# A change to a kernel

A Trainium2 kernel in raw Bass. Each change is traced through the code before it is run; then its result is given, and at the end why.

## The inputs

The reference program's inputs, by name, type and shape:

~~~text
L0_attn_target: float32 [1, 2048, 128]
L0_attn_w_qkv: float32 [128, 384]
L0_attn_w_proj: float32 [128, 128]
L0_attn_b_proj: float32 [128]
L0_attn_ln_gamma: float32 [128]
L0_attn_ln_beta: float32 [128]
L0_ffn_cn_w1: float32 [128, 128]
L0_ffn_cn_b1: float32 [128]
L0_ffn_cn_w2: float32 [128, 64]
L0_ffn_cn_b2: float32 [64]
L0_ffn_cn_w3: float32 [64, 32]
L0_ffn_cn_b3: float32 [32]
L0_ffn_cn_w4: float32 [32, 1]
L0_ffn_cn_b4: float32 [1]
L0_ffn_gc_w1: float32 [128, 64]
L0_ffn_gc_b1: float32 [64]
L0_ffn_gc_w2: float32 [64, 32]
L0_ffn_gc_b2: float32 [32]
L0_ffn_gc_w3: float32 [32, 1]
L0_ffn_gc_b3: float32 [1]
L0_ffn_adaptive_range: float32 [1]
L1_attn_w_qkv: float32 [128, 384]
L1_attn_b_qkv: float32 [384]
L1_attn_a_q: float32 [8, 16]
L1_attn_b_q: float32 [16, 8]
L1_attn_a_v: float32 [8, 16]
L1_attn_b_v: float32 [16, 8]
L1_attn_w_proj: float32 [128, 128]
L1_attn_b_proj: float32 [128]
L1_ffn_router: float32 [128, 8]
L1_ffn_experts_gate: float32 [8, 128, 64]
L1_ffn_experts_up: float32 [8, 128, 64]
L1_ffn_experts_down: float32 [8, 64, 128]
L1_ffn_shared_gate: float32 [128, 128]
L1_ffn_shared_up: float32 [128, 128]
L1_ffn_shared_down: float32 [128, 128]
~~~

## The kernel

This version passes the check below. Parts that the changes do not touch are left out, as marked.

~~~python
import itertools
import math
import numpy as np
import concourse.bass as bass
from concourse import mybir
from contextlib import ExitStack
fp32 = mybir.dt.float32
bf16 = mybir.dt.bfloat16
ALU = mybir.AluOpType
ACT = mybir.ActivationFunctionType
AX = mybir.AxisListType
P = 128
N = 2048
CW = 512
NC = N // CW
TW = 128
NT = N // TW
TPC = CW // TW
# ... lines 19 to 22 left out
HEADS = 16
HD = P // HEADS
# ... lines 25 to 29 left out
HALF = 64
# ... lines 31 to 34 left out
SUB = HALF // HEADS
VC, VW = 32, 16
HALF_CW = CW // 2
TWO_ONES = float(np.array([0x3F803F80], np.uint32).view(np.float32)[0])
EXPERTS = 8
ED = 64
GROUPS = EXPERTS // 2 + 1
def chunk(t, c):
    return t[:, c * CW:(c + 1) * CW]
def tile(t, i):
    return t[:, i * TW:(i + 1) * TW]
class Names:
    def __init__(self, nc, stack, prefix):
        self.nc, self.stack, self.prefix = nc, stack, prefix
    def sem(self, name):
        return self.stack.enter_context(self.nc.semaphore(f"{self.prefix}_{name}"))
    def sb(self, name, shape, dt):
        return self.stack.enter_context(self.nc.sbuf_tensor(f"{self.prefix}_{name}", shape, dt))
    def dram(self, name, shape, dt):
        return self.nc.dram_tensor(f"{self.prefix}_{name}", shape, dt, kind="Internal").ap()
class Constants:
    EARLY = ("cn_w1", "cn_w2", "cn_w3", "cn_w4", "gc_w1", "gc_w2", "gc_w3", "cn_b1", "cn_b2", "cn_b3", "cn_b4",
             "gc_b1", "gc_b2", "gc_b3", "arange")
    LORA = ("aqT", "bq", "avT", "bv", "wqT1", "wvT1", "bq1", "bv1", "wproj1", "bproj1")
    LATE = ("wqkv0", "wproj0", "bproj0", "gamma", "beta", "wqkv1", "bk1", "router", "s_gate", "s_up", "s_down")
    def __init__(self, nc, n, dram, k):
        self.nc, self.dram, self.k = nc, dram, k
        for name in self.EARLY + self.LORA + self.LATE:
            k[name] = n.sb(name, list(dram[name].shape), fp32)
# ... lines 64 to 70 stand in the diff
        k["sign"] = n.sb("sign", [P, 1], fp32)
        k["ident"] = n.sb("ident", [P, P], fp32)
# ... lines 73 to 87 left out
        k["wl"] = {name: n.sb("wl" + name, [P, P], fp32) for name in "qv"}
        k["bias_q"], k["bias_v"], k["bias_o"] = (n.sb(name, [P, 1], fp32) for name in ("bias_q", "bias_v", "bias_o"))
# ... lines 90 to 96 stand in the diff
            sp.dma_start(chunk(k["x"], c), chunk(dram["x"], c)).then_inc(self.x_in[c], 16)
        for name in self.EARLY:
            sp.dma_start(k[name][:, :], dram[name]).then_inc(self.early_in, 16)
        for name in self.LORA:
# ... lines 101 to 107 left out
    def sp_halves(self, sp):
        k = self.k
        sp.wait_ge(self.made, self.IDENT_MADE)
# ... lines 111 to 113 left out
                    sp.dma_start(k[half][HALF * j:HALF * j + HALF, h, :], k[whole][HALF * h:HALF * h + HALF, -TW:])\
                        .then_inc(self.late_in, 16)
# ... lines 116 to 122 stand in the diff
        nc.vector.memset(k["max_ones"][:, :], 0.0)
        nc.vector.memset(k["var_of"][:, :, :], 0.0).then_inc(self.filled, 1)
# ... lines 125 to 130 left out
        dve.wait_ge(self.filled, 4)
        nc.vector.memset(k["v_op"][:, :, :, HD:HD + 1], 1.0).then_inc(self.filled, 1)
# ... lines 133 to 138 stand in the diff
        pool.memset(k["id32"][:, :], 0.0)
        pool.memset(k["mask_q"][:, :], 0.0)
# ... lines 141 to 146 stand in the diff
                           base=0, pattern=[[-1, P]], channel_multiplier=1)
        pool.affine_select(out=k["identb"][:, :], in_=k["identb"][:, :], compare_op=ALU.not_equal, fill=1.0,
                           base=0, pattern=[[-1, P]], channel_multiplier=1)
        pool.affine_select(out=k["mask_q"][:, TW:], in_=k["mask_q"][:, TW:], compare_op=ALU.is_ge, fill=MASK,
                           base=0, pattern=[[-1, TW]], channel_multiplier=1)
        pool.affine_select(out=k["id32"][:, :], in_=k["id32"][:, :], compare_op=ALU.not_equal, fill=1.0,
                           base=0, pattern=[[-1, 32]], channel_multiplier=1).then_inc(made, 1)
        for b in range(1, 4):
            pool.wait_ge(made, 2 + b)
            pool.affine_select(out=k["id32"][:, :], in_=k["id32"][:, :], compare_op=ALU.not_equal, fill=1.0,
                               base=-32 * b, pattern=[[-1, 32]], channel_multiplier=1).then_inc(made, 1)
        pool.memset(k["q_all"][:, :, :].bitcast(fp32), 0.0).then_inc(cleared, 1)
        pool.memset(k["k_all"][:, :, :].bitcast(fp32), 0.0).then_inc(cleared, 1)
        pool.wait_ge(made, 6)
        rows = k["id32"][:, :].rearrange("p (a j d) -> p a j d", a=2, j=2)
        for w, firsts in enumerate((Q_ROWS, K_ROWS)):
            for p, starts in firsts.items():
                for r in starts:
                    out = k["select"][:, w, p, :, :].rearrange("p a (j r) -> p a j r", j=2)[:, :, :, r:r + HD]
                    pool.tensor_copy(out, rows).then_inc(made, 1)
        pool.wait_ge(made, self.SELECT_MADE)
# ... lines 168 to 174 left out
        pool.affine_select(out=k["spread"][:, :, :, :], in_=k["spread"][:, :, :, :], compare_op=ALU.is_equal,
                           fill=0.0, base=0, pattern=[[-1, SUB], [-SUB, HEADS], [0, HD]], channel_multiplier=1)
        pool.affine_select(out=k["pick"][:, :, :, :], in_=k["pick"][:, :, :, :], compare_op=ALU.is_equal,
                           fill=0.0, base=0, pattern=[[-2, EXPERTS // 2], [-1, 2], [0, ED]],
                           channel_multiplier=1).then_inc(cleared, 1)
        for part in (1, 2):
            pool.wait_ge(cleared, 5 + part)
            pool.affine_select(out=k["pick"][:, :, :, :], in_=k["pick"][:, :, :, :], compare_op=ALU.not_equal,
                               fill=1.0, base=-EXPERTS * part, pattern=[[-2, EXPERTS // 2], [-1, 2], [0, ED]],
                               channel_multiplier=1).then_inc(cleared, 1)
    SELECT_MADE, ROWS_CLEARED, ALL_CLEARED = 18, 4, 8
class Norm:
# ... lines 187 to 200 stand in the diff
        mm.then_inc(self.var_ready, 1)
    def pe_spread(self, pe, i, c, bank):
        pe.wait_ge(self.inverted, NC * i + c + 1)
        for u in range(TPC):
# ... lines 205 to 213 stand in the diff
        cen = chunk(self.k["cen"], c)
        self.nc.vector.tensor_tensor(chunk(self.k["sq"], c), cen, cen, ALU.mult).then_inc(self.squared, 1)
# ... lines 216 to 218 left out
    def dve_norm(self, dve, i, c, dst, bank):
        dve.wait_ge(self.spread, NC * i + c + 1)
        self.nc.vector.tensor_tensor(chunk(dst, c), chunk(self.k["cen"], c), self.ps[:, bank, :], ALU.mult)\
            .then_inc(self.out, 1)
    def dve_affine(self, dve, i, c, add_to, bank, done):
        dve.wait_ge(self.spread, NC * i + c + 1)
        cen = chunk(self.k["cen"], c)
        self.nc.vector.scalar_tensor_tensor(out=cen, in0=cen, scalar=self.k["gamma"][:, 0:1], in1=self.ps[:, bank, :],
                                            op0=ALU.mult, op1=ALU.mult).then_inc(self.out, 1)
# ... lines 228 to 236 stand in the diff
            .then_inc(self.std_ready, 1)
class Coupled:
    SUMS, GLOBAL, LORA = 7, 7, 6
    def __init__(self, nc, n, ps, k, norm, ln, x_done, earlier):
        first = earlier is None
        self.nc, self.ps, self.k, self.norm, self.ln, self.x_done, self.first = nc, ps, k, norm, ln, x_done, first
        self.xn, self.x = k["xn"], k["x"]
        self.h1, self.h2, self.h3 = k["h1"], k["h2"], k["h3"]
        self.th, self.base, self.step, self.turned = k["th"], k["base"], k["step"], k["turned"]
# ... lines 246 to 249 left out
        if earlier is None:
            self.summed, self.halves = n.sem("summed"), n.sem("halves")
            self.g_mm, self.g_act, self.scal = n.sem("g_mm"), n.sem("g_act"), n.sem("scal")
            self.w1_done, self.h1_ready, self.w2_done = n.sem("w1_done"), n.sem("h1_ready"), n.sem("w2_done")
            self.h2_ready, self.w3_done, self.h3_ready = n.sem("h2_ready"), n.sem("w3_done"), n.sem("h3_ready")
            self.w4_done, self.th_ready = n.sem("w4_done"), n.sem("th_ready")
            self.turned_in = [n.sem(f"turned_in{c}") for c in range(NC)]
            self.base_ready, self.step_ready, self.updated = n.sem("base_ready"), n.sem("step_ready"), n.sem("updated")
# ... lines 258 to 264 left out
        self.use = 0 if earlier is None else 1
        self.start, self.end = CYCLES * self.use, CYCLES * self.use + CYCLES
        if first:
            self.bd_mm, self.bd_ready = n.sem("bd_mm"), n.sem("bd_ready")
            self.w_mm, self.bias_ready = n.sem("w_mm"), n.sem("bias_ready")
# ... lines 270 to 275 left out
    def pe(self, pe, begun):
        ps, k, xn = self.ps, self.k, self.xn
# ... lines 278 to 296 left out
        if self.first:
            pe.wait_ge(k["constants"].early_in, Constants.EARLY_IN)
        for s in range(self.start, self.end):
# ... lines 300 to 305 left out
            if s > self.start:
                w1(s, 2)
                w2(s, 0)
                w1(s, 3)
# ... lines 310 to 315 stand in the diff
                    pe.wait_ge(self.bd_ready, 2)
                    for b, (name, _, _, w_t) in enumerate(lora_parts):
                        pe.matmul(ps[:, self.LORA, 2 * P + P * b:2 * P + P * b + P], k[w_t][:, :], k["bd"][name][:, :],
                                  start=True, stop=True, skip_group_check=True)
                        pe.matmul(ps[:, self.LORA, b:b + 1], k["bd"][name][:, :], k["b" + name + "1"][:, :],
                                  start=True, stop=True, skip_group_check=True).then_inc(self.w_mm, 1)
# ... lines 322 to 325 left out
            for c in range(NC):
                mm = pe.matmul(ps[0:H2, self.GLOBAL, 0:1], k["gc_w1"][:, :], self.total[:, c:c + 1],
                               start=(c == 0), stop=(c == NC - 1))
            mm.then_inc(self.g_mm, 1)
            w3(s, 0)
            pe.wait_ge(self.g_act, 3 * self.use + 1)
            pe.matmul(ps[0:H3, self.GLOBAL, 1:2], k["gc_w2"][:, :], self.g1[:, :], start=True, stop=True,
                      skip_group_check=True).then_inc(self.g_mm, 1)
            w1(s, 3)
            pe.wait_ge(self.g_act, 3 * self.use + 2)
            pe.matmul(ps[:, self.GLOBAL, 2:3], k["gc_w3"][:, :], self.g2[:, :], start=True, stop=True,
                      skip_group_check=True).then_inc(self.g_mm, 1)
# ... lines 338 to 341 left out
            if self.first:
                pe.wait_ge(k["constants"].lora_in, Constants.LORA_IN)
                pe.wait_ge(k["constants"].made, Constants.IDENT_MADE)
                for b, (name, a_t, b_m, _) in enumerate(lora_parts):
                    for u in range(2):
# ... lines 347 to 356 stand in the diff
                if s > self.start:
# ... lines 358 to 363 left out
    def act(self, act):
        nc, ps, k = self.nc, self.ps, self.k
# ... lines 366 to 383 left out
        if self.first:
            act.wait_ge(k["constants"].early_in, Constants.EARLY_IN)
# ... lines 386 to 430 left out
    def dve_update(self, dve, s, c):
# ... lines 432 to 437 left out
        nc.vector.tensor_tensor(chunk(self.xn, c), chunk(self.base, c), chunk(self.step, c), ALU.add).then_inc(self.updated, 1)
# ... lines 439 to 443 left out
        nc, ps, k = self.nc, self.ps, self.k
# ... lines 445 to 451 left out
        nc, ps, k = self.nc, self.ps, self.k
# ... lines 453 to 457 left out
    def dve_bias(self, dve):
        dve.wait_ge(self.w_mm, 3)
        self.nc.vector.tensor_tensor(self.k["bias_o"][:, :], self.ps[:, self.LORA, 2:3], self.k["bproj1"][:, :], ALU.add)\
            .then_inc(self.bias_ready, 1)
    def dve(self, dve):
        nc, ps, k = self.nc, self.ps, self.k
# ... lines 464 to 494 left out
class Experts:
    def __init__(self, nc, n, ps, k, norm, ln, next_ln):
        self.nc, self.ps, self.k, self.norm, self.ln, self.next_ln = nc, ps, k, norm, ln, next_ln
        self.xn, self.x = k["xn"], k["x"]
        self.routed, self.lg_ready, self.chain, self.exped = n.sem("routed"), n.sem("lg_ready"), n.sem("chain"), n.sem("exped")
        self.parted, self.turned, self.coef_ready = n.sem("parted"), n.sem("turned"), n.sem("coef_ready")
        self.gate_done, self.up_done, self.silued = n.sem("gate_done"), n.sem("up_done"), n.sem("silued")
        self.gated, self.bc_done, self.hid_ready = n.sem("gated"), n.sem("bc_done"), n.sem("hid_ready")
        self.down_done, self.added = n.sem("down_done"), n.sem("added")
        self.steps = [(c, GROUPS - 1) for c in range(NC)] + [(c, g) for c in range(NC) for g in range(GROUPS - 1)]
        self.links = 0
    BC, TURN, DOWN = 4, 5, 6
# ... lines 507 to 509 left out
    def pe(self, pe, spread_late, before=None):
        ps, k, xn, steps = self.ps, self.k, self.xn, self.steps
        turn = ps[:, self.TURN, :].bitcast(bf16)
        def router(r):
            pe.wait_ge(self.norm.out, NC * self.ln + 2 * r + 2)
            for t in range(2 * TPC * r, 2 * TPC * r + 2 * TPC):
                mm = pe.matmul(ps[:, self.TURN - r, EXPERTS * t:EXPERTS * t + EXPERTS], tile(xn, t), k["router"][:, :],
                               start=True, stop=True, skip_group_check=True)
            mm.then_inc(self.routed, 1)
# ... lines 519 to 540 left out
        def transposes(r):
# ... lines 542 to 545 left out
            for t in range(2 * TPC):
                mm = pe.transpose(turn[0:3 * EXPERTS, TW * t:TW * t + TW],
                                  k["parts"][:, 2 * TPC * r + t, :, :].rearrange("p a e -> p (a e)"), k["identb"][:, :])
            mm.then_inc(self.turned, 1)
# ... lines 550 to 556 left out
        pe.wait_ge(k["constants"].late_in, Constants.LATE_IN)
        pe.wait_ge(k["constants"].cleared, Constants.ALL_CLEARED)
# ... lines 559 to 562 left out
        if before is not None:
            before.pe_shares(pe, NC - 1, self.BC)
        gate_up(0)
        if before is not None:
            before.pe_project(pe, NC - 1, self.BC)
        gate_up(1)
        if before is None:
# ... lines 570 to 576 stand in the diff
                down(i - 1)
            if i == 1 and before is not None:
                norm.pe_spread(pe, self.ln, NC - 1, self.BC)
            if i + 2 < len(steps):
                gate_up(i + 2)
            if i == 0 and before is not None:
                norm.pe_var(pe, self.ln, NC - 1, self.BC)
# ... lines 584 to 591 left out
            if ln is not None:
# ... lines 593 to 610 stand in the diff
        turn = ps[:, self.TURN, :].bitcast(bf16)
# ... lines 612 to 616 left out
        for i in range(len(self.steps)):
# ... lines 618 to 624 stand in the diff
                r = 0 if i == 4 else 1
# ... lines 626 to 630 left out
                act.wait_ge(self.hid_ready, i - 1)
# ... lines 632 to 642 stand in the diff
        lg, pr, pa, sc, rank, coef, parts = (k[name] for name in ("lg", "pr", "pa", "sc", "rank", "coef", "parts"))
# ... lines 644 to 648 left out
        def logits(r):
            tiles = slice(2 * TPC * r, 2 * TPC * r + 2 * TPC)
            scores = ps[:, self.TURN - r, 2 * TPC * EXPERTS * r:2 * TPC * EXPERTS * (r + 1)].rearrange("p (t e) -> p t e", e=EXPERTS)
            dve.wait_ge(self.routed, r + 1)
            link(nc.vector.tensor_reduce(top[:, tiles, 0], scores, AX.X, ALU.max))
            nc.vector.tensor_tensor(lg[:, tiles, :], scores, top[:, tiles, :].to_broadcast([P, 2 * TPC, EXPERTS]),
                                    ALU.subtract).then_inc(self.lg_ready, 1)
# ... lines 656 to 712 left out
        if before is not None:
            before.dve_divide(dve, last, self.BC)
        probabilities(0)
        shared(0)
        if before is not None:
# ... lines 718 to 724 stand in the diff
            self.norm.dve_invert(dve, self.ln, last)
# ... lines 726 to 728 left out
        if before is not None:
            self.norm.dve_norm(dve, self.ln, last, self.xn, self.BC)
# ... lines 731 to 737 left out
        norm, ln = self.norm, self.next_ln
        for i in range(NC, len(steps)):
# ... lines 740 to 751 left out
            if g == 0 and c >= 1:
# ... lines 753 to 767 stand in the diff
    def __init__(self, causal):
# ... lines 769 to 798 left out
    def with_ends(self, order):
        last = max(i for i, o in enumerate(order) if o[0] == "fill")
# ... lines 801 to 880 left out
class Attention:
    ST, SUM, MX = 3, 3, 4
    def __init__(self, nc, n, ps, k, causal, lora, weights, wproj, bproj, into, out_done, done, norm, ln, end_bank, earlier):
        self.nc, self.ps, self.k, self.causal, self.lora = nc, ps, k, causal, lora
        self.plan = Plan(causal)
        self.NP = 12 if causal else 8
        self.weights, self.wproj, self.bproj, self.into, self.out_done = weights, wproj, bproj, into, out_done
        self.done, self.norm, self.ln, self.end_bank = done, norm, ln, end_bank
        self.xn, self.num = k["xn"], k["cen"]
# ... lines 890 to 934 left out
        for bank, w in ((k_bank, 1), (q_bank, 0)):
# ... lines 936 to 953 left out
        for i, bank, w in ((2 * c, k_bank, 1), (2 * c + 1, q_bank, 0)):
# ... lines 955 to 966 left out
    def act_values(self, act, c):
        act.wait_ge(self.v_done, c + 1)
        if self.causal and c == 0:
            act.wait_ge(self.k["constants"].filled, Constants.FILLED)
# ... lines 971 to 973 left out
    def dve_rest(self, dve, c):
        k_bank, q_bank = self.qk_banks(c)
        for i, bank, w in ((2 * c, k_bank, 1), (2 * c + 1, q_bank, 0)):
            dve.wait_ge(self.hi_ready, i + 1)
            hi, rest = chunk(self.k["part"][:, w, 0, :], c), chunk(self.rest[w], c)
            if self.lora:
                self.nc.vector.scalar_tensor_tensor(out=rest, in0=self.ps[:, bank, :], scalar=self.bias[w][:, 0:1], in1=hi,
                                                    op0=ALU.add, op1=ALU.subtract).then_inc(self.rest_ready, 1)
            else:
                self.nc.vector.tensor_tensor(rest, self.ps[:, bank, :], hi, ALU.subtract).then_inc(self.rest_ready, 1)
    def pool_low(self, pool, c):
        for i, w in ((2 * c, 1), (2 * c + 1, 0)):
            pool.wait_ge(self.mid_ready, i + 1)
            pool.tensor_tensor(chunk(self.k["part"][:, w, 2, :], c), chunk(self.rest[w], c),
                               chunk(self.k["part"][:, w, 1, :], c), ALU.subtract).then_inc(self.lo_ready, 1)
    def build_bank(self, b):
        return (0, 4, 1, 5, 0, 4)[b] if self.causal else self.BUILD_BANKS[b]
    def pe_build(self, pe, b):
        w, pair, c = self.built[b]
        rows = slice(32 * (pair // 2), 32 * (pair // 2) + 32)
        if self.causal and b == 0:
            pe.wait_ge(self.k["constants"].made, Constants.SELECT_MADE)
# ... lines 996 to 1017 left out
        for p in range(3):
            mm = pe.matmul(self.ps[:, self.build_bank(b), :], self.k["select"][rows, w, p, pair % 2, :],
                           chunk(self.k["part"][rows, w, p, :], c), start=(p == 0), stop=(p == 2))
        mm.then_inc(self.built_mm, 1)
    def act_build(self, act, b):
        w, pair, c = self.built[b]
        act.wait_ge(self.built_mm, b + 1)
        if self.causal and b == 1:
            act.wait_ge(self.k["constants"].cleared, Constants.ROWS_CLEARED)
# ... lines 1027 to 1032 left out
    def dve_build(self, dve, b):
        w, pair, c = self.built[b]
        dve.wait_ge(self.built_mm, b + 1)
        if self.causal and b == 0:
            dve.wait_ge(self.k["constants"].cleared, Constants.ROWS_CLEARED)
        self.nc.vector.tensor_scalar(chunk(self.k["k_all"][:, pair, :], c), self.ps[:, self.build_bank(b), :],
                                     self.k["max_ones"][:, 0:1], None, ALU.add).then_inc(self.k_built, 1)
    def pe_end(self, pe, c, piece):
        bank, half = self.end_bank + c, piece % 2
        cols = slice(HALF_CW * half, HALF_CW * half + HALF_CW)
        own = slice(CW * c + HALF_CW * half, CW * c + HALF_CW * half + HALF_CW)
        if piece < 2:
# ... lines 1045 to 1047 left out
            if self.causal and piece == 0 and c == 0:
                pe.wait_ge(self.k["constants"].cleared, Constants.ALL_CLEARED)
            w = CW // SUB
            for t in range(SUB // 2 * half, SUB // 2 * half + SUB // 2):
                mm = pe.matmul(self.ps[:, bank, w * t:w * t + w], self.k["spread"][:, t, :, :].rearrange("p h d -> p (h d)"),
                               self.k["den"][:, c, :], start=True, stop=True, skip_group_check=True)
            if half:
                mm.then_inc(self.spread, 1)
        elif piece < 4:
            pe.wait_ge(self.normed, c + 1)
            mm = pe.matmul(self.ps[:, bank, cols], self.wproj, self.num[:, own], start=True, stop=True, skip_group_check=True)
            if half:
# ... lines 1060 to 1069 stand in the diff
            self.dve_divide(dve, c, bank)
# ... lines 1071 to 1077 stand in the diff
        q_all, k_all, v_op, maxparts, prob, q_max = (k[name] for name in ("q_all", "k_all", "v_op", "maxparts", "prob", "q_max"))
        diagonal = self.diagonal
# ... lines 1080 to 1090 left out
        def fill(m, f):
# ... lines 1092 to 1105 left out
            for j in range(2):
                head = slice(HALF * j, HALF * j + HALF)
                mm = pe.matmul(ps[:, MX + 2 * (u % 2) + j, 0:width], q_all[head, pair, q0:q0 + TW],
                               k_all[head, pair, CW * kc:CW * kc + width], start=True, stop=True)
            if causal and kc == c and qt >= 2:
                for h in range(2):
                    for j in range(2):
                        head = slice(HALF * j, HALF * j + HALF)
                        mm = pe.matmul(ps[:, MX + 2 * (u % 2) + j, width - TW:width], k["ident_h"][head, h, :],
                                       k["hide_q"][head, h, :], start=False, stop=True, skip_group_check=True)
            mm.then_inc(self.mx_filled, 1)
        def turn_max(m):
# ... lines 1118 to 1127 left out
            for qt in range(TPC):
                mm = pe.matmul(tile(out, qt), maxparts[:, qt, :], k["identb"][:, :], start=False, stop=True,
                               skip_group_check=True)
            mm.then_inc(self.st_filled, 1)
# ... lines 1132 to 1145 left out
        def sum_values(t):
# ... lines 1147 to 1154 left out
            first = q0 // TW
            for half in range(2):
                for j in range(2):
                    g = 2 * half + j
                    weights = v_op[:, i, 2 * pair + j, :]
                    if causal:
                        own = prob[:, (2 * t + j) % NP, :].rearrange("p (b h e) -> p b h e", b=TPC, h=2)[:, first:TPC, half, :]
# ... lines 1162 to 1167 left out
            mm.then_inc(self.pv_done, 1)
        if causal:
            pe.wait_ge(k["constants"].late_in, Constants.LATE_IN)
# ... lines 1171 to 1216 left out
        nc, ps, k, plan, ST, SUM, NP = self.nc, self.ps, self.k, self.plan, self.ST, self.SUM, self.NP
# ... lines 1218 to 1253 left out
        nc, ps, k, plan, MX = self.nc, self.ps, self.k, self.plan, self.MX
# ... lines 1255 to 1389 left out
def macaron(nc, dram, out):
    with ExitStack() as stack:
        n = Names(nc, stack, "m")
        ps = stack.enter_context(nc.psum_tensor("ps", [P, 8, CW], fp32))
        k = {"x": n.sb("x", [P, N], fp32), "xn": n.sb("xn", [P, N], fp32)}
        x, xn = k["x"], k["xn"]
        k["cen"], k["sq"], k["warm"] = n.sb("cen", [P, N], fp32), n.sb("sq", [P, N], fp32), n.sb("warm", [P, 3], fp32)
        constants = k["constants"] = Constants(nc, n, dram, k)
# ... lines 1398 to 1420 left out
        x_done, att_done, stored = n.sem("x_done"), n.sem("att_done"), n.sem("stored")
        k["std"] = n.sb("std", [32, NC, TW], fp32)
        norm, norm_m = Norm(nc, Names(nc, stack, "n"), ps, k), Norm(nc, Names(nc, stack, "nm"), ps, k)
        LN_M = 0
        LN_A, LN_B, LN_C, LN_D, LN_E, LN_F = range(6)
        ffn_a = Coupled(nc, Names(nc, stack, "af"), ps, k, norm, LN_A, x_done, None)
# ... lines 1427 to 1437 left out
        with nc.Block() as block:
# ... lines 1439 to 1460 left out
            def _(pe):
                def keep_clock(count):
                    for _ in range(count):
# ... lines 1464 to 1489 stand in the diff
                norm.pe_spread(pe, LN_B, 2, 2)
                pe.wait_ge(norm.out, NC * LN_B + 2)
                att_b.pe_queries_keys(pe, 1)
                norm.pe_spread(pe, LN_B, 3, 3)
                pe.wait_ge(norm.out, NC * LN_B + 3)
# ... lines 1495 to 1497 left out
                pe.wait_ge(norm.out, NC * LN_B + 4)
# ... lines 1499 to 1502 left out
                def b_end(phase, c):
                    if phase == 0:
                        att_b.pe_shares(pe, c, c)
                    elif phase == 1:
# ... lines 1507 to 1522 stand in the diff
                    for c in range(NC):
                        if 0 <= t - c < 8:
                            b_end(t - c, c)
# ... lines 1526 to 1544 stand in the diff
                norm.pe_var(pe, LN_E, 3, 7)
                norm.pe_spread(pe, LN_E, 2, 6)
                pe.wait_ge(norm.out, NC * LN_E + 2)
                att_e.pe_queries_keys(pe, 1)
                norm.pe_spread(pe, LN_E, 3, 7)
# ... lines 1550 to 1552 left out
                for c in (0, 1, 2):
                    norm.pe_var(pe, LN_F, c, 5 + c)
# ... lines 1555 to 1557 left out
            @block.vector
# ... lines 1559 to 1565 stand in the diff
                norm.dve_norm(dve, LN_A, 1, xn, 1)
                ffn_a.dve_total(dve, 0)
                norm.dve_norm(dve, LN_A, 2, xn, 2)
                ffn_a.dve_total(dve, 1)
                norm.dve_norm(dve, LN_A, 3, xn, 3)
                ffn_a.dve_total(dve, 2)
                ffn_a.dve_total(dve, 3)
# ... lines 1573 to 1591 stand in the diff
                att_b.dve_rest(dve, 1)
# ... lines 1593 to 1598 left out
                def b_end(phase, c):
# ... lines 1600 to 1602 left out
                        att_b.dve_divide(dve, c, c)
# ... lines 1604 to 1616 stand in the diff
                        norm.dve_norm(dve, LN_C, c, xn, c)
# ... lines 1618 to 1623 left out
                norm.dve_norm(dve, LN_C, 2, xn, 2)
                norm.dve_norm(dve, LN_C, 3, xn, 3)
# ... lines 1626 to 1628 left out
                ffn_end(ffn_c, LN_D, NC)
                norm.dve_norm(dve, LN_D, 2, xn, NC + 2)
                norm.dve_norm(dve, LN_D, 3, xn, NC + 3)
# ... lines 1632 to 1638 stand in the diff
                norm.dve_norm(dve, LN_E, 2, xn, 6)
                att_e.dve_rest(dve, 1)
                norm.dve_norm(dve, LN_E, 3, xn, 7)
# ... lines 1642 to 1651 left out
            def _(act):
                def warm(function):
                    col = (ACT.Sqrt, ACT.Gelu, ACT.Exp).index(function)
                    nc.scalar.activation(k["warm"][:, col:col + 1], k["eps"][:, :], function)
# ... lines 1656 to 1674 stand in the diff
                    att_b.act_high(act, c)
# ... lines 1676 to 1683 left out
                att_b.act_loop(act)
# ... lines 1685 to 1697 stand in the diff
                            b_end(t - c, c)
                warm(ACT.Gelu)
                ffn_c.act(act)
                ffn_end(LN_D, NC, ACT.Exp)
# ... lines 1702 to 1710 stand in the diff
                att_e.act_values(act, 0)
# ... lines 1712 to 1717 left out
                for c in (0, 1, 2):
                    norm.act_root(act, LN_F, c, 5 + c)
# ... lines 1720 to 1753 left out
def kernel(**inputs):
# ... lines 1755 to 1758 left out
    dram = {name: nc.dram_tensor(f"in_{name}", a.shape, mybir.dt.from_np(a.dtype), kind="ExternalInput").ap()
# ... lines 1760 to 1764 left out
~~~

## The check

Each version is built for the chip and then run in the instruction-level simulator with its race detector on. The run must end, and the outputs must be finite and agree with the reference within bounds. A version can fail by a data race, a semaphore race, a deadlock, NaN or inf, wrong values, a read of memory that it has not written, or a refusal by the build. The simulator fills memory that was never written with NaN and refuses most reads of bytes that still belong to an earlier tile.

## Change 1, to the kernel above

~~~diff
--- before.py
+++ after.py
@@ -64,7 +64,7 @@
         k["e_gate"] = n.sb("e_gate", [P, EXPERTS, ED], fp32)
         k["e_up"] = n.sb("e_up", [P, EXPERTS, ED], fp32)
         k["e_down"] = n.sb("e_down", [P, EXPERTS // 2, P], fp32)
-        k["mean_of"] = n.sb("mean_of", [P, P], fp32)
+        k["centre_of"] = n.sb("centre_of", [P, P], fp32)
         k["var_of"] = n.sb("var_of", [P, TPC, 32], fp32)
         k["row_of"] = n.sb("row_of", [32, TPC, TW], fp32)
         k["eps"] = n.sb("eps", [P, 1], fp32)
@@ -90,7 +90,7 @@
         self.x_in = [n.sem(f"x_in{c}") for c in range(NC)]
         self.early_in, self.lora_in, self.late_in = n.sem("early_in"), n.sem("lora_in"), n.sem("late_in")
         self.filled, self.made, self.cleared = n.sem("filled"), n.sem("made"), n.sem("cleared")
-    ROWS_MADE, IDENT_MADE, CLEARED = 2, 3, 6
+    CENTRE_MADE, ROWS_MADE, IDENT_MADE, CLEARED = 2, 2, 3, 6
     def sp(self, sp):
         k, dram = self.k, self.dram
         for c in range(NC):
@@ -116,7 +116,6 @@
     EARLY_IN, LORA_IN, LATE_IN = 16 * len(EARLY), 16 * len(LORA), 16 * (len(LATE) + 3 + 8)
     def dve(self, dve):
         nc, k = self.nc, self.k
-        nc.vector.memset(k["mean_of"][:, :], 1.0 / P)
         nc.vector.memset(k["eps"][:, :], EPS)
         for b, sign in enumerate((1.0, -1.0, -1.0, 1.0)):
             nc.vector.memset(k["sign"][32 * b:32 * b + 32, :], sign)
@@ -133,6 +132,7 @@
     FILLED = 5
     def pool(self, pool):
         k, made, cleared = self.k, self.made, self.cleared
+        pool.memset(k["centre_of"][:, :], -1.0 / P)
         pool.memset(k["row_of"][:, :, :], 0.0)
         pool.memset(k["ident"][:, :], 0.0)
         pool.memset(k["identb"][:, :], 0.0)
@@ -141,6 +141,8 @@
         pool.memset(k["maxparts"][:, :, :], 0.0)
         pool.memset(k["select"][:, :, :, :, :], 0.0).then_inc(made, 1)
         pool.wait_ge(made, 1)
+        pool.affine_select(out=k["centre_of"][:, :], in_=k["centre_of"][:, :], compare_op=ALU.not_equal, fill=1.0 - 1.0 / P,
+                           base=0, pattern=[[-1, P]], channel_multiplier=1)
         pool.affine_select(out=k["row_of"][:, :, :], in_=k["row_of"][:, :, :], compare_op=ALU.not_equal, fill=1.0,
                            base=0, pattern=[[-1, TPC], [0, TW]], channel_multiplier=1).then_inc(made, 1)
         pool.affine_select(out=k["ident"][:, :], in_=k["ident"][:, :], compare_op=ALU.not_equal, fill=1.0,
@@ -187,14 +189,16 @@
     def __init__(self, nc, n, ps, k):
         self.nc, self.ps, self.k = nc, ps, k
         self.std = k["std"]
-        self.mean_ready, self.centred, self.squared = n.sem("mean_ready"), n.sem("centred"), n.sem("squared")
+        self.centre_ready, self.centred, self.squared = n.sem("centre_ready"), n.sem("centred"), n.sem("squared")
         self.var_ready, self.std_ready, self.inverted = n.sem("var_ready"), n.sem("std_ready"), n.sem("inverted")
         self.spread, self.out = n.sem("spread"), n.sem("out")
-    def pe_mean(self, pe, i, c, src, bank):
-        pe.matmul(self.ps[:, bank, :], self.k["mean_of"][:, :], chunk(src, c), start=True, stop=True)\
-            .then_inc(self.mean_ready, 1)
-    def pe_var(self, pe, i, c, bank):
+    def pe_centre(self, pe, i, c, src, bank):
+        pe.matmul(self.ps[:, bank, :], self.k["centre_of"][:, :], chunk(src, c), start=True, stop=True)\
+            .then_inc(self.centre_ready, 1)
+    def pe_var(self, pe, i, c, bank, apart=False):
         pe.wait_ge(self.squared, NC * i + c + 1)
+        if not apart:
+            pe.wait_ge(self.centred, NC * i + c + 1)
         for u in range(TPC):
             mm = pe.matmul(self.ps[0:32, bank, 0:TW], self.k["var_of"][:, u, :], tile(self.k["sq"], TPC * c + u),
                            start=(u == 0), stop=(u == TPC - 1))
@@ -205,9 +209,11 @@
             mm = pe.matmul(tile(self.ps[:, bank, :], u), self.k["row_of"][:, u, :], self.std[:, c, :],
                            start=True, stop=True, skip_group_check=True)
         mm.then_inc(self.spread, 1)
-    def dve_centre(self, dve, i, c, src, bank):
-        dve.wait_ge(self.mean_ready, NC * i + c + 1)
-        self.nc.vector.tensor_tensor(chunk(self.k["cen"], c), chunk(src, c), self.ps[:, bank, :], ALU.subtract)\
+    def dve_centre(self, dve, i, c, bank, squared_here=False):
+        dve.wait_ge(self.centre_ready, NC * i + c + 1)
+        if not squared_here:
+            dve.wait_ge(self.squared, NC * i + c + 1)
+        self.nc.vector.tensor_copy(chunk(self.k["cen"], c), self.ps[:, bank, :])\
             .then_inc(self.centred, 1)
     def dve_square(self, dve, i, c):
         dve.wait_ge(self.centred, NC * i + c + 1)
@@ -228,9 +234,9 @@
         dve.wait_ge(self.out, NC * i + c + 1)
         self.nc.vector.scalar_tensor_tensor(out=chunk(add_to, c), in0=cen, scalar=self.k["beta"][:, 0:1],
                                             in1=chunk(add_to, c), op0=ALU.add, op1=ALU.add).then_inc(done, 1)
-    def act_square(self, act, i, c):
-        act.wait_ge(self.centred, NC * i + c + 1)
-        self.nc.scalar.activation(chunk(self.k["sq"], c), chunk(self.k["cen"], c), ACT.Square).then_inc(self.squared, 1)
+    def act_square(self, act, i, c, bank):
+        act.wait_ge(self.centre_ready, NC * i + c + 1)
+        self.nc.scalar.activation(chunk(self.k["sq"], c), self.ps[:, bank, :], ACT.Square).then_inc(self.squared, 1)
     def act_root(self, act, i, c, bank):
         act.wait_ge(self.var_ready, NC * i + c + 1)
         self.nc.scalar.activation(self.std[:, c, :], self.ps[0:32, bank, 0:TW], ACT.Sqrt, bias=self.k["eps"][0:32, 0:1])\
@@ -310,6 +316,10 @@
                 w3(s, 0)
                 w2(s, 1)
                 w4(s, 0)
+                if self.first and s == self.start + 2:
+                    pe.wait_ge(self.bias_ready, 2)
+                    pe.matmul(ps[:, self.LORA, 2:3], k["wproj1"][:, :], k["bias_v"][:, :], start=True, stop=True,
+                              skip_group_check=True).then_inc(self.w_mm, 1)
                 w3(s, 1)
                 w4(s, 1)
                 if self.first and s == self.start + 1:
@@ -347,10 +357,6 @@
                         mm = pe.matmul(ps[:, self.LORA, P * b:P * b + P], k[a_t][:, u, :], k[b_m][:, u, :],
                                        start=(u == 0), stop=(u == 1))
                     mm.then_inc(self.bd_mm, 1)
-        if self.first:
-            pe.wait_ge(self.bias_ready, 2)
-            pe.matmul(ps[:, self.LORA, 2:3], k["wproj1"][:, :], k["bias_v"][:, :], start=True, stop=True,
-                      skip_group_check=True).then_inc(self.w_mm, 1)
     def sp(self, sp):
         for s in range(self.start, self.end):
             for c in range(NC):
@@ -570,7 +576,7 @@
             router(1)
         else:
             pe.wait_ge(before.out_done, before.done + NC)
-            self.norm.pe_mean(pe, self.ln, NC - 1, self.x, self.BC)
+            self.norm.pe_centre(pe, self.ln, NC - 1, self.x, self.BC)
         norm, ln, x = self.norm, self.next_ln, self.x
         for i in range(len(steps)):
             if i >= 1:
@@ -593,18 +599,18 @@
                 if i == 10:
                     pe.wait_ge(self.added, NC + 1)
                     pe.wait_ge(self.coef_ready, 2)
-                    norm.pe_mean(pe, ln, 0, x, self.TURN)
+                    norm.pe_centre(pe, ln, 0, x, self.TURN)
                 elif i == 12:
                     norm.pe_var(pe, ln, 0, self.TURN)
                 elif i == 14:
                     norm.pe_spread(pe, ln, 0, self.TURN)
                 elif i == 16:
                     pe.wait_ge(norm.out, NC * ln + 1)
-                    norm.pe_mean(pe, ln, 1, x, self.TURN)
+                    norm.pe_centre(pe, ln, 1, x, self.TURN)
                 elif i == 18:
                     norm.pe_var(pe, ln, 1, self.TURN)
                     pe.wait_ge(self.added, NC + 3)
-                    norm.pe_mean(pe, ln, 2, x, self.DOWN)
+                    norm.pe_centre(pe, ln, 2, x, self.DOWN)
         down(len(steps) - 1)
     def act(self, act, before=None):
         nc, ps, k = self.nc, self.ps, self.k
@@ -618,7 +624,7 @@
             if i == 5:
                 exponentials(1)
             if i == 2 and before is not None:
-                self.norm.act_square(act, self.ln, NC - 1)
+                self.norm.act_square(act, self.ln, NC - 1, self.BC)
             if i == 3 and before is not None:
                 self.norm.act_root(act, self.ln, NC - 1, self.BC)
             if i == 4 or i == 11:
@@ -632,11 +638,11 @@
             nc.scalar.activation(k["act_g"][:, i % 2, :], ps[:, i % 2, :], ACT.Silu).then_inc(self.silued, 1)
             if self.next_ln is not None:
                 if i == 13:
-                    self.norm.act_square(act, self.next_ln, 0)
+                    self.norm.act_square(act, self.next_ln, 0, self.TURN)
                 elif i == 14:
                     self.norm.act_root(act, self.next_ln, 0, self.TURN)
                 elif i == 19:
-                    self.norm.act_square(act, self.next_ln, 1)
+                    self.norm.act_square(act, self.next_ln, 1, self.TURN)
     def dve(self, dve, before=None):
         nc, ps, k, steps = self.nc, self.ps, self.k, self.steps
         last = NC - 1
@@ -718,7 +724,7 @@
             before.dve_add(dve, last, self.BC)
         best(0, 0)
         if before is not None:
-            self.norm.dve_centre(dve, self.ln, last, self.x, self.BC)
+            self.norm.dve_centre(dve, self.ln, last, self.BC)
         shared(1)
         best(0, 1)
         if before is not None:
@@ -753,15 +759,15 @@
                 add(NC + c - 1, i)
             if ln is not None:
                 if i == 11:
-                    norm.dve_centre(dve, ln, 0, self.x, self.TURN)
+                    norm.dve_centre(dve, ln, 0, self.TURN)
                 elif i == 14:
                     norm.dve_invert(dve, ln, 0)
                 elif i == 16:
                     norm.dve_norm(dve, ln, 0, self.xn, self.TURN)
                 elif i == 17:
-                    norm.dve_centre(dve, ln, 1, self.x, self.TURN)
+                    norm.dve_centre(dve, ln, 1, self.TURN)
                 elif i == 19:
-                    norm.dve_centre(dve, ln, 2, self.x, self.DOWN)
+                    norm.dve_centre(dve, ln, 2, self.DOWN)
         add(2 * NC - 1, len(steps))
 class Plan:
     AHEAD = 6
@@ -1060,10 +1066,10 @@
                 mm.then_inc(self.projected, 1)
         else:
             pe.wait_ge(self.out_done, self.done + c + 1)
-            mm = pe.matmul(self.ps[:, bank, cols], self.k["mean_of"][:, :], self.into[:, own], start=True, stop=True,
+            mm = pe.matmul(self.ps[:, bank, cols], self.k["centre_of"][:, :], self.into[:, own], start=True, stop=True,
                            skip_group_check=True)
             if half:
-                mm.then_inc(self.norm.mean_ready, 1)
+                mm.then_inc(self.norm.centre_ready, 1)
     def dve_end(self, dve, c, piece):
         bank = self.end_bank + c
         if piece == 1:
@@ -1071,7 +1077,7 @@
         elif piece == 3:
             self.dve_add(dve, c, bank)
         elif piece == 5:
-            self.norm.dve_centre(dve, self.ln, c, self.into, bank)
+            self.norm.dve_centre(dve, self.ln, c, bank, True)
             self.norm.dve_square(dve, self.ln, c)
     def pe_loop(self, pe):
         ps, k, plan, causal, ST, SUM, MX, NP = self.ps, self.k, self.plan, self.causal, self.ST, self.SUM, self.MX, self.NP
@@ -1464,26 +1470,27 @@
                         pe.matmul(ps[:, 2, :], k["identb"][:, :], k["maxparts"][:, :, :].rearrange("p q r -> p (q r)"),
                                   start=True, stop=True)
                 pe.wait_ge(constants.filled, 3)
+                pe.wait_ge(constants.made, Constants.CENTRE_MADE)
                 for c in range(NC):
                     pe.wait_ge(constants.x_in[c], 16)
-                    norm.pe_mean(pe, LN_A, c, x, c)
+                    norm.pe_centre(pe, LN_A, c, x, c)
                 for c in range(NC):
-                    norm.pe_var(pe, LN_A, c, c)
+                    norm.pe_var(pe, LN_A, c, NC + c, True)
                 pe.wait_ge(constants.made, Constants.ROWS_MADE)
                 for c in (0, 1):
                     norm.pe_spread(pe, LN_A, c, c)
                 ffn_a.pe(pe, False)
                 for c in (0, 1, 2):
                     pe.wait_ge(x_done, A_DONE + c + 1)
-                    norm.pe_mean(pe, LN_B, c, x, c)
-                norm.pe_var(pe, LN_B, 0, 0)
+                    norm.pe_centre(pe, LN_B, c, x, c)
+                norm.pe_var(pe, LN_B, 0, NC + 0, True)
                 pe.wait_ge(x_done, A_DONE + 4)
-                norm.pe_mean(pe, LN_B, 3, x, 3)
-                norm.pe_var(pe, LN_B, 1, 1)
+                norm.pe_centre(pe, LN_B, 3, x, 3)
+                norm.pe_var(pe, LN_B, 1, NC + 1, True)
                 norm.pe_spread(pe, LN_B, 0, 0)
-                norm.pe_var(pe, LN_B, 2, 2)
+                norm.pe_var(pe, LN_B, 2, NC + 2, True)
                 norm.pe_spread(pe, LN_B, 1, 1)
-                norm.pe_var(pe, LN_B, 3, 3)
+                norm.pe_var(pe, LN_B, 3, NC + 3, True)
                 pe.wait_ge(constants.late_in, Constants.LATE_IN)
                 pe.wait_ge(norm.out, NC * LN_B + 1)
                 att_b.pe_queries_keys(pe, 0)
@@ -1507,16 +1514,16 @@
                         att_b.pe_project(pe, c, NC + c)
                     elif phase == 2:
                         pe.wait_ge(att_done, c + 1)
-                        norm_m.pe_mean(pe, LN_M, c, xn, c)
+                        norm_m.pe_centre(pe, LN_M, c, xn, c)
                     elif phase == 3:
-                        norm_m.pe_var(pe, LN_M, c, c)
+                        norm_m.pe_var(pe, LN_M, c, NC + c, True)
                     elif phase == 4:
                         norm_m.pe_spread(pe, LN_M, c, c)
                     elif phase == 5:
                         pe.wait_ge(x_done, B_DONE + c + 1)
-                        norm.pe_mean(pe, LN_C, c, x, c)
+                        norm.pe_centre(pe, LN_C, c, x, c)
                     elif phase == 6:
-                        norm.pe_var(pe, LN_C, c, c)
+                        norm.pe_var(pe, LN_C, c, NC + c, True)
                     elif c < 2:
                         norm.pe_spread(pe, LN_C, c, c)
                 for t in range(8 + NC - 1):
@@ -1526,19 +1533,19 @@
                 ffn_c.pe(pe, False)
                 for c in (0, 1, 2):
                     pe.wait_ge(x_done, C_DONE + c + 1)
-                    norm.pe_mean(pe, LN_D, c, x, NC + c)
-                norm.pe_var(pe, LN_D, 0, NC)
+                    norm.pe_centre(pe, LN_D, c, x, NC + c)
+                norm.pe_var(pe, LN_D, 0, 0, True)
                 pe.wait_ge(x_done, C_DONE + 4)
-                norm.pe_mean(pe, LN_D, 3, x, NC + 3)
-                norm.pe_var(pe, LN_D, 1, NC + 1)
+                norm.pe_centre(pe, LN_D, 3, x, NC + 3)
+                norm.pe_var(pe, LN_D, 1, 1, True)
                 norm.pe_spread(pe, LN_D, 0, NC)
-                norm.pe_var(pe, LN_D, 2, NC + 2)
+                norm.pe_var(pe, LN_D, 2, 2, True)
                 norm.pe_spread(pe, LN_D, 1, NC + 1)
-                norm.pe_var(pe, LN_D, 3, NC + 3)
+                norm.pe_var(pe, LN_D, 3, 3, True)
                 moe_d.pe(pe, True)
                 att_e.pe_queries_keys(pe, 0)
                 pe.wait_ge(moe_d.added, 2 * NC)
-                norm.pe_mean(pe, LN_E, 3, x, 7)
+                norm.pe_centre(pe, LN_E, 3, x, 7)
                 norm.pe_var(pe, LN_E, 2, 6)
                 norm.pe_spread(pe, LN_E, 1, Experts.TURN)
                 att_e.pe_values(pe, 0)
@@ -1559,7 +1566,7 @@
             def _(dve):
                 constants.dve(dve)
                 for c in range(NC):
-                    norm.dve_centre(dve, LN_A, c, x, c)
+                    norm.dve_centre(dve, LN_A, c, c)
                 for c in range(NC):
                     norm.dve_invert(dve, LN_A, c)
                 norm.dve_norm(dve, LN_A, 0, xn, 0)
@@ -1573,19 +1580,19 @@
                 ffn_a.dve(dve)
                 def ffn_end(ffn, ln, bank):
                     ffn.dve_update(dve, ffn.end - 1, 2)
-                    norm.dve_centre(dve, ln, 0, x, bank)
+                    norm.dve_centre(dve, ln, 0, bank)
                     ffn.dve_update(dve, ffn.end - 1, 3)
-                    norm.dve_centre(dve, ln, 1, x, bank + 1)
-                    norm.dve_centre(dve, ln, 2, x, bank + 2)
+                    norm.dve_centre(dve, ln, 1, bank + 1)
+                    norm.dve_centre(dve, ln, 2, bank + 2)
                     norm.dve_invert(dve, ln, 0)
-                    norm.dve_centre(dve, ln, 3, x, bank + 3)
+                    norm.dve_centre(dve, ln, 3, bank + 3)
                     norm.dve_invert(dve, ln, 1)
                     norm.dve_norm(dve, ln, 0, xn, bank)
                     norm.dve_invert(dve, ln, 2)
                     norm.dve_norm(dve, ln, 1, xn, bank + 1)
                     norm.dve_invert(dve, ln, 3)
+                ffn_a.dve_bias(dve)
                 ffn_end(ffn_a, LN_B, 0)
-                ffn_a.dve_bias(dve)
                 att_b.dve_rest(dve, 0)
                 norm.dve_norm(dve, LN_B, 2, xn, 2)
                 norm.dve_norm(dve, LN_B, 3, xn, 3)
@@ -1604,13 +1611,13 @@
                     elif phase == 1:
                         att_b.dve_add(dve, c, NC + c)
                     elif phase == 2:
-                        norm_m.dve_centre(dve, LN_M, c, xn, c)
+                        norm_m.dve_centre(dve, LN_M, c, c)
                     elif phase == 3:
                         norm_m.dve_invert(dve, LN_M, c)
                     elif phase == 4:
                         norm_m.dve_affine(dve, LN_M, c, x, c, x_done)
                     elif phase == 5:
-                        norm.dve_centre(dve, LN_C, c, x, c)
+                        norm.dve_centre(dve, LN_C, c, c)
                     elif phase == 6:
                         norm.dve_invert(dve, LN_C, c)
                     elif c < 2:
@@ -1632,7 +1639,7 @@
                 moe_d.dve(dve)
                 norm.dve_invert(dve, LN_E, 1)
                 att_e.dve_rest(dve, 0)
-                norm.dve_centre(dve, LN_E, 3, x, 7)
+                norm.dve_centre(dve, LN_E, 3, 7)
                 norm.dve_norm(dve, LN_E, 1, xn, Experts.TURN)
                 norm.dve_invert(dve, LN_E, 2)
                 norm.dve_invert(dve, LN_E, 3)
@@ -1656,19 +1663,19 @@
                 act.wait_ge(constants.filled, 3)
                 warm(ACT.Sqrt)
                 for c in range(NC):
-                    norm.act_square(act, LN_A, c)
+                    norm.act_square(act, LN_A, c, c)
                 for c in range(NC):
-                    norm.act_root(act, LN_A, c, c)
+                    norm.act_root(act, LN_A, c, NC + c)
                 warm(ACT.Gelu)
                 ffn_a.act(act)
                 def ffn_end(ln, bank, then):
                     warm(ACT.Sqrt)
                     for c in range(3):
-                        norm.act_square(act, ln, c)
-                    norm.act_root(act, ln, 0, bank)
-                    norm.act_square(act, ln, 3)
+                        norm.act_square(act, ln, c, bank + c)
+                    norm.act_root(act, ln, 0, NC - bank)
+                    norm.act_square(act, ln, 3, bank + 3)
                     for c in range(1, NC):
-                        norm.act_root(act, ln, c, bank + c)
+                        norm.act_root(act, ln, c, NC - bank + c)
                     warm(then)
                 ffn_end(LN_B, 0, ACT.Exp)
                 for c in (0, 1):
@@ -1685,13 +1692,13 @@
                 warm(ACT.Sqrt)
                 def b_end(phase, c):
                     if phase == 2:
-                        norm_m.act_square(act, LN_M, c)
+                        norm_m.act_square(act, LN_M, c, c)
                     elif phase == 3:
-                        norm_m.act_root(act, LN_M, c, c)
+                        norm_m.act_root(act, LN_M, c, NC + c)
                     elif phase == 5:
-                        norm.act_square(act, LN_C, c)
+                        norm.act_square(act, LN_C, c, c)
                     elif phase == 6:
-                        norm.act_root(act, LN_C, c, c)
+                        norm.act_root(act, LN_C, c, NC + c)
                 for t in range(8 + NC - 1):
                     for c in range(NC):
                         if 0 <= t - c < 8:
@@ -1702,9 +1709,9 @@
                 moe_d.act(act)
                 warm(ACT.Sqrt)
                 norm.act_root(act, LN_E, 1, Experts.TURN)
-                norm.act_square(act, LN_E, 2)
+                norm.act_square(act, LN_E, 2, 6)
                 att_e.act_high(act, 0)
-                norm.act_square(act, LN_E, 3)
+                norm.act_square(act, LN_E, 3, 7)
                 att_e.act_middle(act, 0)
                 norm.act_root(act, LN_E, 2, 6)
                 norm.act_root(act, LN_E, 3, 7)
~~~

### Trace

1. The diff, in order.
- `mean_of` becomes `centre_of` (`[P, P]` fp32, same size), built by Pool with a memset and an `affine_select`. `CENTRE_MADE = 2` is new.
- `pe_centre` writes centred values to PSUM.
- `act_square` reads that bank, and `dve_centre` copies it to `cen`.
- `pe_var` also waits on `centred` unless `apart`.
- The bias matmul (bank 6, column 2) moves to step `start + 2`.
- `Experts` passes banks BC, TURN and DOWN. `pe_end` and `dve_end` use the new names, with `squared_here=True`.
- The LN_A, B, M and C variances move to banks 4..7, and LN_D's to 0..3.
- `dve_bias` moves ahead of `ffn_end`.

2. `centre_of`: the memset is -1/P, and the select keeps the input where p - j is not 0 and fills 1 - 1/P on the diagonal. That is I - 1/P, symmetric, so `lhsT.T @ x` is x minus its mean. Values agree with the old subtraction.

3. Is `centre_of` complete at `made` = 2? The select has no increment of its own; the `row_of` select behind it does. The Trainium skill's GPSIMD page completes an instruction when all eight cores are done, and each core takes its shares in order. So the completion of `row_of` covers it. Pool has waited for `made` 1 (the memsets) first, and nothing on PE feeds that.

4. LN_A: PE writes banks 0..3. ACT waits `centre_ready` and increments `squared`; `dve_centre` waits on both. The two readers of one bank are therefore serial, which the PSUM page's collision rule requires. `pe_var(..., NC + c, True)` waits only on `squared`, but writes bank 4 + c while DVE may read bank c. `pe_spread` into bank c waits `inverted`, and every invert stands behind all four centres on DVE.

5. LN_B: DVE runs `dve_bias`, update 2, then centre 0, which waits for ACT's square 0. Does that close a cycle? Square 0 follows `ffn_a.act` and needs PE's centre 0, behind `x_done` + 1. Update 3 stands later on DVE, and square 3 alone needs it: ACT does squares 0, 1, 2 and root 0 first. Root 0 needs `pe_var` 0, which PE issues before waiting `A_DONE + 4`. DVE reaches update 3 after centre 0 with no need of square 3. No cycle in the printed lines.

6. Bank 6: `pe_var(LN_B, 2, 6, True)` could overwrite the bias that `dve_bias` reads. PE first waits `A_DONE + 3`, whose chunk 2 update is `dve_update(end - 1, 2)`, after `dve_bias` on DVE. Moving `dve_bias` up supplies this order. For bank 4, `squared` comes from ACT after all its FFN reads.

7. The bias matmul now waits `bias_ready` 2 in the middle of step `start + 2`. `w_mm` reaches 2 in step `start + 1`. Where DVE makes `bias_ready` 2, and the value of `CYCLES`, lie in left-out lines. Its inputs come from the earlier step, so nothing printed makes a cycle.

8. Does attention b write bank 7 before LN_B's root 3 has read it? `pe_queries_keys(1)` waits `out` 2 and follows spread 2 (`inverted` 3), neither of which covers root 3. Its banks are not printed. Bank 6 is unlikely: in the passing version `dve_bias` read bank 6 after `norm` 1, so an `out` 2 wait would not have protected it. Banks 0, 1 and 4, 5 match `build_bank`. For 4 and 5, spread 1 waits roots 0 and 1. Not shown to fail.

9. `b_end`, chunk c: phase 1 uses bank 4 + c, and `att_done` orders its reader before phase 2. Phase 3 variance takes bank 4 + c after `squared`. In one t the order is PE, ACT, DVE for phases 2, 3, 5 and 6; in these phases PE waits for DVE only from the previous t. At the first t with phase 2 (t = 2, c = 0), at t = 5, and at the last (t = 10, c = 3), no backward edge appears. Before phase 5 rewrites `cen` there stands `x_done` from `dve_affine`.

10. LN_D variance now lies in banks 0..3, which `gate_up` uses next: silu reads bank `i % 2`. Root 0 and root 1 are covered by spread 1. Could `gate_up` strike bank 2 or 3 before roots 2 and 3? Spreads 2 and 3 must occur inside `moe_d.pe(pe, True)`, since `router(1)` waits `out` 4 there. If they precede `gate_up(0)`, `inverted` 4 covers all roots. Those lines are left out, so this stays the weakest place.

11. `moe_d`, i = 11: DVE's centre 0 waits for ACT's square 0, issued only after silu 13. Is that a deadlock? Silu 13 needs `gate_up(13)`, which PE issues at i = 11, and `hid_ready` 12 (`i - 1`), i.e. steps 0..11. If DVE's step 11 precedes the `ln` block in its iteration, as the layout suggests, both are met. PE's own `pe_var` 0 stands at i = 12, after `gate_up(13)`.

12. i = 17: the same with square 1 at ACT's i = 19. That needs `hid_ready` 18 (step 17) and `gate_up(19)` at PE's i = 17, both before PE's `pe_var` 1 at i = 18. i = 19: centre 2 needs square 2, which ACT issues after root 1; root 1 needs `pe_var` 1, satisfied by square 1 and centre 1. `pe_centre` 2 needs `added` NC + 3, given by DVE at i = 16. All reachable, with `add(2 * NC - 1)` behind them.

13. LN_E chunk 3: ACT's square 3 follows `act_high(0)`, whose keys and queries PE issued earlier. DVE's `dve_rest(0)` needs only `act_high`, then centre 3 needs square 3. `act_middle(0)` follows and has its rest. `pe_var` 2 in bank 6 waits both `squared` and `centred`.

14. LN_F: `squared` is raised by DVE for chunks 0..2 and by ACT for chunk 3. ACT's square no longer waits on `centred`. PE waits `squared` for chunks 0..2 in the printed loop of `pe_var`, and the centre 3 matmul is a later part of its stream. So ACT's increment comes after the three from DVE, and each wait has one meaning. In bank BC, ACT's square at i = 2 precedes its `hid_ready` wait, so DVE is not waiting on itself.

15. Operands: ScalarE and VectorE may read PSUM, each with one input there and an SBUF output.

16. The riskiest new access is LN_D's variance in banks 0..3, next to `gate_up`; the late spreads' wait on `inverted` would close it. The `moe_d` order at i = 11 is closed by `gate_up(i + 2)` and `hid_ready, i - 1`. No printed line gives a fault, so a pass is forecast, with a PSUM race second and a hang third.

Verdict before the run: it passes the check (chance of passing: 73 in 100).

### Result

The version passed the check. It also gave the right result on a Trainium2 chip.

## Why change 1 passed

A near version failed with a data race:

~~~text
PsumBankConflict: PSUM bank conflict (core 0): Activation READ(ps) and the earlier DVE READ(ps) both use PSUM bank 0, partitions 0-31, and nothing orders them: the earlier instruction is DVE instruction #16 and engine Activation is only synchronized with DVE instructions through #13.
Prior Instruction I-13952 : DVE TensorCopy wait:S[n_centre_ready]>=1 out=[dt.float32@m_cen_set:[[2048, 128], [1, 512]]] in=[dt.float32@ps_set:[[4096, 128], [1, 512]]]  update:S[n_centred]++1
[cut]
~~~

From that version to this one (the hunks that bear on the fault; 8 others are left out):

~~~diff
--- before.py
+++ after.py
@@ -196,7 +196,8 @@
         pe.matmul(self.ps[:, bank, :], self.k["centre_of"][:, :], chunk(src, c), start=True, stop=True)\
             .then_inc(self.centre_ready, 1)
-    def pe_var(self, pe, i, c, bank):
+    def pe_var(self, pe, i, c, bank, apart=False):
         pe.wait_ge(self.squared, NC * i + c + 1)
-        pe.wait_ge(self.centred, NC * i + c + 1)
+        if not apart:
+            pe.wait_ge(self.centred, NC * i + c + 1)
         for u in range(TPC):
             mm = pe.matmul(self.ps[0:32, bank, 0:TW], self.k["var_of"][:, u, :], tile(self.k["sq"], TPC * c + u),
@@ -209,6 +210,8 @@
                            start=True, stop=True, skip_group_check=True)
         mm.then_inc(self.spread, 1)
-    def dve_centre(self, dve, i, c, bank):
+    def dve_centre(self, dve, i, c, bank, squared_here=False):
         dve.wait_ge(self.centre_ready, NC * i + c + 1)
+        if not squared_here:
+            dve.wait_ge(self.squared, NC * i + c + 1)
         self.nc.vector.tensor_copy(chunk(self.k["cen"], c), self.ps[:, bank, :])\
             .then_inc(self.centred, 1)
@@ -1075,5 +1078,5 @@
             self.dve_add(dve, c, bank)
         elif piece == 5:
-            self.norm.dve_centre(dve, self.ln, c, bank)
+            self.norm.dve_centre(dve, self.ln, c, bank, True)
             self.norm.dve_square(dve, self.ln, c)
     def pe_loop(self, pe):
@@ -1473,5 +1476,5 @@
                     norm.pe_centre(pe, LN_A, c, x, c)
                 for c in range(NC):
-                    norm.pe_var(pe, LN_A, c, c)
+                    norm.pe_var(pe, LN_A, c, NC + c, True)
                 pe.wait_ge(constants.made, Constants.ROWS_MADE)
                 for c in (0, 1):
@@ -1481,12 +1484,12 @@
                     pe.wait_ge(x_done, A_DONE + c + 1)
                     norm.pe_centre(pe, LN_B, c, x, c)
-                norm.pe_var(pe, LN_B, 0, 0)
+                norm.pe_var(pe, LN_B, 0, NC + 0, True)
                 pe.wait_ge(x_done, A_DONE + 4)
                 norm.pe_centre(pe, LN_B, 3, x, 3)
-                norm.pe_var(pe, LN_B, 1, 1)
+                norm.pe_var(pe, LN_B, 1, NC + 1, True)
                 norm.pe_spread(pe, LN_B, 0, 0)
-                norm.pe_var(pe, LN_B, 2, 2)
+                norm.pe_var(pe, LN_B, 2, NC + 2, True)
                 norm.pe_spread(pe, LN_B, 1, 1)
-                norm.pe_var(pe, LN_B, 3, 3)
+                norm.pe_var(pe, LN_B, 3, NC + 3, True)
                 pe.wait_ge(constants.late_in, Constants.LATE_IN)
                 pe.wait_ge(norm.out, NC * LN_B + 1)
@@ -1589,6 +1592,6 @@
                     norm.dve_norm(dve, ln, 1, xn, bank + 1)
                     norm.dve_invert(dve, ln, 3)
+                ffn_a.dve_bias(dve)
                 ffn_end(ffn_a, LN_B, 0)
-                ffn_a.dve_bias(dve)
                 att_b.dve_rest(dve, 0)
                 norm.dve_norm(dve, LN_B, 2, xn, 2)
~~~

The risky change is that one PSUM bank now has two readers on different engines. `act_square` reads `self.ps[:, bank, :]` on ScalarE, and `dve_centre` copies the same bank on VectorE, both released by `centre_ready`. The Trainium skill's PSUM page says that two engines on one bank and quadrant at once collide, reads against reads included.

The line that keeps them apart is `dve.wait_ge(self.squared, NC * i + c + 1)` under `if not squared_here`: the copy starts only after ScalarE's square has completed. Where DVE does the squaring itself, `dve_end` passes `True`, and no ScalarE square of that chunk reads the bank.

The near version lacked that wait. Its message names an Activation read and a DVE `TensorCopy` on bank 0, with nothing ordering them; the copy's only wait is `n_centre_ready` at 1 and it writes `m_cen`, so it is LN_A's chunk 0 centre. The Activation read is likely chunk 0's square; the message does not print that instruction.

The wait makes the copy later, so this version also lets `pe_var` skip `centred` where it writes another bank (`NC + c` while the copy reads `c`, and the reverse in LN_D), and moves `dve_bias` ahead of `ffn_end`, because LN_B's variance now takes bank 6.

The trace in hindsight. The forecast was right. Step 4 decided it: `dve_centre` waits on both semaphores, so the two readers are serial. Steps 5 and 6 correctly follow what the added wait and the new variance banks require on DVE.

Step 10 rested on left-out lines (where spreads 2 and 3 stand in `moe_d.pe`), step 8 on the unprinted banks of `pe_queries_keys`, step 7 on `CYCLES` and on where DVE raises `bias_ready`, step 11 on layout, and step 14 partly on LN_F lines not printed. The pass settles these doubts for the simulator, and the right result on the chip agrees for that run.

To carry over. When a second engine starts reading a PSUM bank and quadrant that another engine also reads, check that the two reads are ordered, as the semaphore does here, since both waiting on the same producer does not order them. Then check that the added wait closes no cycle and that any bank moved to make room is free of its earlier reader.
